# A change to a kernel

A Trainium2 kernel in raw Bass. Each change is traced through the code before it is run; then its result is given, and at the end why.

## The inputs

From the reference program:

~~~python
kernel_name = 'mk_dlrm_tower_d1_rec_r8_4d5736'
~~~

The reference program's inputs, by name, type and shape:

~~~text
dense_ctx: float32 [512, 16]
ids: int32 [512, 32]
tbl_0: float32 [1250, 256]
tbl_1: float32 [1000, 256]
tbl_2: float32 [1000, 256]
tbl_3: float32 [1250, 256]
tbl_4: float32 [1250, 256]
tbl_5: float32 [1000, 256]
tbl_6: float32 [1000, 256]
tbl_7: float32 [12500, 256]
tbl_8: float32 [1000, 256]
tbl_9: float32 [1000, 256]
tbl_10: float32 [1250, 256]
tbl_11: float32 [12500, 256]
tbl_12: float32 [1000, 256]
tbl_13: float32 [1000, 256]
tbl_14: float32 [1250, 256]
tbl_15: float32 [1000, 256]
tbl_16: float32 [1250, 256]
tbl_17: float32 [1250, 256]
tbl_18: float32 [12500, 256]
tbl_19: float32 [1000, 256]
tbl_20: float32 [1000, 256]
tbl_21: float32 [1250, 256]
tbl_22: float32 [1250, 256]
tbl_23: float32 [1000, 256]
tbl_24: float32 [1000, 256]
tbl_25: float32 [1000, 256]
tbl_26: float32 [12500, 256]
tbl_27: float32 [1000, 256]
tbl_28: float32 [12500, 256]
tbl_29: float32 [1250, 256]
tbl_30: float32 [12500, 256]
tbl_31: float32 [1250, 256]
W_top1: float32 [512, 512]
b_top1: float32 [512]
W_top2: float32 [512, 256]
b_top2: float32 [256]
W_top3: float32 [256, 1]
~~~

## The kernel

This version passes the check below.

~~~python
from contextlib import ExitStack
import concourse.bass as bass
from concourse import mybir
P = 128
F = 32
D = 256
B = 512
DENSE = 16
H1, H2 = 512, 256
KD = D // P
FH = 4
HOT_ROWS = 1000
HP, HC = 125, 8
HH = HC // 2
UNIT = 32
FS = P // UNIT
SLOTS = F // FS
PAIRS = SLOTS // 2
TILE = 128
TILES = B // TILE
UNITS = TILE // UNIT
HOT_B = B - TILE
EX = P // F
GROUPS = UNIT // EX
QJ = F // EX
N1, N2 = H1 // P, H2 // P
HI, LO = 0, 1
def dlrm_program(nc, tables, row_ids, row_base, hot_ids, hot_row_number, dense_t, identity,
                 w1, w1_dense, b1, w2, b2, w3, y):
    f32, f32r, i32 = mybir.dt.float32, mybir.dt.float32r, mybir.dt.int32
    ACT = mybir.ActivationFunctionType
    ALU = mybir.AluOpType
    with ExitStack() as ctx:
        def sb(name, shape, dt=f32):
            return ctx.enter_context(nc.sbuf_tensor(name, shape, dt))
        def ps(name, shape):
            return ctx.enter_context(nc.psum_tensor(name, shape, f32))
        def sem(name):
            return ctx.enter_context(nc.semaphore(name))
        ids_sb = sb("ids_sb", [P, TILES * UNITS * SLOTS], i32)
        base_sb = sb("base_sb", [P, TILES * UNITS * SLOTS], i32)
        row_idx = sb("row_idx", [P, TILES * UNITS * SLOTS], i32)
        tile_idx = sb("tile_idx", [P, UNITS * SLOTS], i32)
        hot_ids_sb = sb("hot_ids_sb", [HP, FH, HOT_B], i32)
        hot_row_sb = sb("hot_row_sb", [HP, HC])
        one_hot = sb("one_hot", [HP, 2, HC, HOT_B], f32r)
        hot_table = sb("hot_table", [HP, 2, 2, HC, D], f32r)
        hot_t = sb("hot_t", [P, KD, HOT_B, FH])
        ident = sb("ident", [P, P])
        emb = sb("emb", [P, UNITS * SLOTS, D])
        emb_t = sb("emb_t", [P, 2, 2, KD, UNIT, F], f32r)
        feat = sb("feat", [P, QJ, B])
        dense_sb = sb("dense_sb", [DENSE, B])
        w1_sb = sb("w1_sb", [P, QJ, H1])
        w1_dense_sb = sb("w1_dense_sb", [DENSE, H1])
        w2_sb = sb("w2_sb", [P, N1, H2])
        w3_sb = sb("w3_sb", [P, N2])
        b1_sb = sb("b1_sb", [P, N1])
        b2_sb = sb("b2_sb", [P, N2])
        h1 = sb("h1", [P, N1, TILE])
        h2 = sb("h2", [P, N2, TILE])
        y_sb = sb("y_sb", [1, B])
        def staged(f, half):
            words = HH * D
            place = w1_sb[0:HP, :, :].rearrange("p a b -> p (a b)")
            return place[:, (f % 2 * 2 + half) * words:(f % 2 * 2 + half + 1) * words]
        def hot_part(f, half, part):
            return hot_table[:, f % 2, part, half * HH:(half + 1) * HH, :].rearrange("p k d -> p (k d)")
        tr_ps = [ps(f"tr_ps{i}", [P, KD, UNIT, 2 * FS]) for i in range(2)]
        dots_ps = ps("dots_ps", [P, GROUPS, 2, P])
        top_ps = [ps(f"top_ps{i}", [P, 4, TILE]) for i in range(2)]
        def hot_ps(c):
            return top_ps[c][:, 0:HOT_B // TILE, :].rearrange("p a b -> p (a b)")
        ids_loaded = sem("ids_loaded")
        hot_row_loaded = sem("hot_row_loaded")
        hot_ids_loaded = [sem(f"hot_ids_loaded{f}") for f in range(FH)]
        table_loaded = [[sem(f"table_loaded{f}_{half}") for half in range(2)] for f in range(FH)]
        ident_loaded = sem("ident_loaded")
        biases_loaded = sem("biases_loaded")
        weights_loaded = sem("weights_loaded")
        idx_based = sem("idx_based")
        idx_ready = sem("idx_ready")
        units_begun = sem("units_begun")
        gathered = [[sem(f"gathered{u}_{p}") for p in range(PAIRS)] for u in range(UNITS)]
        one_hot_ready = sem("one_hot_ready")
        hi_split = sem("hi_split")
        lo_split = sem("lo_split")
        hot_done = sem("hot_done")
        hot_copied = sem("hot_copied")
        transposed = sem("transposed")
        pair_hi = sem("pair_hi")
        pair_lo = sem("pair_lo")
        hot_hi = sem("hot_hi")
        hot_lo = sem("hot_lo")
        dots_done = sem("dots_done")
        hi_lo_out = sem("hi_lo_out")
        extracted = sem("extracted")
        l1_done = sem("l1_done")
        h1_ready = sem("h1_ready")
        l2_done = sem("l2_done")
        h2_ready = sem("h2_ready")
        l3_done = sem("l3_done")
        y_ready = sem("y_ready")
        y_stored = sem("y_stored")
        WEIGHT_LOADS = 4 + QJ
        block = ctx.enter_context(nc.Block())
        @block.sync
        def _(sp):
            sp.dma_start(ids_sb[:], row_ids).then_inc(ids_loaded, 16)
            sp.dma_start(base_sb[:], row_base).then_inc(ids_loaded, 16)
            sp.dma_start(hot_row_sb[:], hot_row_number).then_inc(hot_row_loaded, 16)
            for f in range(FH):
                if f < 2:
                    sp.dma_start(hot_ids_sb[:, f, :], hot_ids[f].partition_broadcast(HP)).then_inc(hot_ids_loaded[f], 16)
            for f in range(FH):
                if f >= 2:
                    sp.dma_start(hot_ids_sb[:, f, :], hot_ids[f].partition_broadcast(HP)).then_inc(hot_ids_loaded[f], 16)
                    sp.wait_ge(lo_split, 2 * (f - 1))
                first_row = tables.shape[0] - (FH - f) * HOT_ROWS
                table = tables[first_row:first_row + HOT_ROWS, :].rearrange("(p h k) d -> h p (k d)", h=2, k=HH)
                for half in range(2):
                    if f > 0:
                        sp.wait_ge(transposed, (f - 1) * PAIRS + half + 2)
                    sp.dma_start(staged(f, half), table[half]).then_inc(table_loaded[f][half], 16)
                if f == 0:
                    sp.dma_start(ident[:], identity).then_inc(ident_loaded, 16)
            sp.dma_start(dense_sb[:], dense_t).then_inc(weights_loaded, 16)
            sp.dma_start(w1_dense_sb[:], w1_dense).then_inc(weights_loaded, 16)
            sp.dma_start(w2_sb[:], w2).then_inc(weights_loaded, 16)
            sp.dma_start(w3_sb[:], w3).then_inc(weights_loaded, 16)
            sp.dma_start(b1_sb[:], b1).then_inc(biases_loaded, 16)
            sp.dma_start(b2_sb[:], b2).then_inc(biases_loaded, 16)
            sp.wait_ge(lo_split, 2 * FH)
            for j in range(QJ):
                sp.wait_ge(transposed, (UNITS - 1) * PAIRS + 1 + j // 2)
                sp.dma_start(w1_sb[:, j, :], w1[:, j, :]).then_inc(weights_loaded, 16)
            sp.wait_ge(y_ready, TILES)
            sp.dma_start(y, y_sb[:]).then_inc(y_stored, 16)
            sp.wait_ge(y_stored, 16)
        @block.gpsimd
        def _(pool):
            def gather_tile(t, t_first):
                for u in range(UNITS):
                    pool.wait_ge(idx_ready, t * UNITS + u + 1)
                    if not t_first:
                        pool.wait_ge(transposed, ((t - 1) * UNITS + u + 1) * PAIRS)
                    pool.sem_inc(units_begun, 1)
                    for s in range(SLOTS if t_first else SLOTS - 1):
                        slot = u * SLOTS + s
                        nc.gpsimd.indirect_dma_start(
                            emb[:, slot, :], None, tables,
                            bass.IndirectOffsetOnAxis(tile_idx[:, slot:slot + 1], 0),
                        ).then_inc(gathered[u][s // 2], 16)
            gather_tile(0, True)
            for t in range(1, TILES):
                gather_tile(t, False)
        @block.tensor
        def _(pe):
            def select_hot(f, c):
                if c == 0:
                    pe.wait_ge(one_hot_ready, f + 1)
                if f > 0:
                    pe.wait_ge(hot_copied, (f - 1) * KD + c + 1)
                for half in range(2):
                    if c == 0:
                        pe.wait_ge(lo_split, 2 * f + half + 1)
                    for part in (HI, LO):
                        for k in range(half * HH, (half + 1) * HH):
                            last = nc.tensor.matmul(hot_ps(c), hot_table[:, f % 2, part, k, c * P:(c + 1) * P],
                                                    one_hot[:, f % 2, k, :], start=(part == HI and k == 0),
                                                    stop=(part == LO and k == HC - 1))
                last.then_inc(hot_done, 1)
            def transpose_pair(t, u, p, t_first=False):
                if p < PAIRS - 1:
                    pe.wait_ge(gathered[u][p], 32 * t + 32)
                else:
                    pe.wait_ge(gathered[u][p], 16 * t + 32)
                if not (t_first and u == 0 and p < 2):
                    pe.wait_ge(pair_lo, (t * UNITS + u) * PAIRS + p - 1)
                slots = (2 * p, 2 * p + 1) if p < PAIRS - 1 or t_first else (2 * p,)
                for s in slots:
                    for c in range(KD):
                        last = nc.tensor.transpose(tr_ps[p % 2][:, c, :, (s % 2) * FS:(s % 2 + 1) * FS],
                                                   emb[:, u * SLOTS + s, c * P:(c + 1) * P], ident[:])
                last.then_inc(transposed, 1)
            def products(n, u, hot=True):
                pe.wait_ge(pair_lo, (n + 1) * PAIRS)
                if hot:
                    pe.wait_ge(hot_lo, n - UNITS + 1)
                if not (isinstance(n, int) and n == 0):
                    pe.wait_ge(extracted, n)
                for g in range(GROUPS):
                    for c in range(KD):
                        group = emb_t[:, u % 2, :, c, g * EX:(g + 1) * EX, :].rearrange("p a e f -> p a (e f)")
                        last = nc.tensor.matmul(dots_ps[:, g, :, :], group[:, HI, :], group,
                                                start=(c == 0), stop=(c == KD - 1))
                last.then_inc(dots_done, 1)
            def layer1_dense(t, m, start):
                return nc.tensor.matmul(top_ps[m % 2][:, m // 2, :], w1_dense_sb[:, m * P:(m + 1) * P],
                                        dense_sb[:, t * TILE:(t + 1) * TILE], start=start, stop=not start)
            def layer1(t, m, dense_before=False):
                if m == 0:
                    pe.wait_ge(weights_loaded, WEIGHT_LOADS * 16)
                    pe.wait_ge(extracted, (t + 1) * UNITS)
                if m >= 2:
                    pe.wait_ge(h1_ready, t * N1 + m - 1)
                out = top_ps[m % 2][:, m // 2, :]
                for j in range(QJ):
                    nc.tensor.matmul(out, w1_sb[:, j, m * P:(m + 1) * P], feat[:, j, t * TILE:(t + 1) * TILE],
                                     start=(j == 0), stop=False)
                last = layer1_dense(t, m, False)
                last.then_inc(l1_done, 1)
            def layer2(t):
                pe.wait_ge(h1_ready, (t + 1) * N1)
                for m in range(N2):
                    for k in range(N1):
                        last = nc.tensor.matmul(top_ps[m % 2][:, 2, :], w2_sb[:, k, m * P:(m + 1) * P],
                                                h1[:, k, :], start=(k == 0), stop=(k == N1 - 1))
                    last.then_inc(l2_done, 1)
            def layer3(t):
                pe.wait_ge(h2_ready, (t + 1) * N2)
                for k in range(N2):
                    last = nc.tensor.matmul(top_ps[0][0:1, 3, :], w3_sb[:, k:k + 1], h2[:, k, :],
                                            start=(k == 0), stop=(k == N2 - 1))
                last.then_inc(l3_done, 1)
            def first_tile():
                for u in range(UNITS):
                    transpose_pair(0, u, 0, True)
                    transpose_pair(0, u, 1, True)
                    if u > 0:
                        products(u - 1, u - 1, False)
                    select_hot(u, 0)
                    transpose_pair(0, u, 2, True)
                    transpose_pair(0, u, 3, True)
                    select_hot(u, 1)
            def unit(t, u, hot_before=True):
                transpose_pair(t, u, 0)
                transpose_pair(t, u, 1)
                products(t * UNITS + u - 1, (u - 1) % UNITS, hot_before)
                if u == 1:
                    layer1(t - 1, 0)
                if u == 2:
                    layer1(t - 1, 2)
                if u == 3:
                    layer2(t - 1)
                transpose_pair(t, u, 2)
                transpose_pair(t, u, 3)
                if u == 1:
                    layer1(t - 1, 1)
                if u == 2:
                    layer1(t - 1, 3)
                if u == 3:
                    layer3(t - 1)
            pe.wait_ge(ident_loaded, 16)
            first_tile()
            unit(1, 0, False)
            for u in range(1, UNITS):
                unit(1, u)
            for t in range(2, TILES):
                for u in range(UNITS):
                    unit(t, u)
            products(TILES * UNITS - 1, UNITS - 1)
            for m in range(N1):
                layer1(TILES - 1, m)
            layer2(TILES - 1)
            layer3(TILES - 1)
        def blocks_out(part, t, u, e):
            for q in range(EX):
                src = dots_ps[e * F:(e + 1) * F, :, part, e * F + q * QJ:e * F + (q + 1) * QJ]
                dst = feat[q * F:(q + 1) * F, :, t * TILE + u * UNIT:t * TILE + (u + 1) * UNIT]
                yield dst.rearrange("i j (g e) -> i g j e", e=EX)[:, :, :, e], src
        def pair_copies(part, u, p, t_first):
            n = 2 * FS if p < PAIRS - 1 or t_first else FS
            dst = emb_t[:, u % 2, part, :, :, 2 * p * FS:2 * p * FS + n]
            return dst.rearrange("p c e f -> p (c e) f"), tr_ps[p % 2][:, :, :, 0:n].rearrange("p c e f -> p (c e) f")
        def hot_view(part, u):
            return emb_t[:, u % 2, part, :, :, F - FH:F]
        def hot_unit(t, u):
            return hot_t[:, :, (t - 1) * TILE + u * UNIT:(t - 1) * TILE + (u + 1) * UNIT, :]
        @block.scalar
        def _(act):
            def split_table(f):
                for half in range(2):
                    act.wait_ge(table_loaded[f][half], 16)
                    if f >= 2 and half == 0:
                        act.wait_ge(hot_done, (f - 1) * KD)
                    nc.scalar.copy(hot_part(f, half, HI), staged(f, half)).then_inc(hi_split, 1)
            def copy_hot(f, c):
                act.wait_ge(hot_done, f * KD + c + 1)
                nc.scalar.copy(hot_t[:, c, :, f], hot_ps(c)).then_inc(hot_copied, 1)
            def hi_pair(t, u, p, t_first=False):
                act.wait_ge(transposed, (t * UNITS + u) * PAIRS + p + 1)
                dst, src = pair_copies(HI, u, p, t_first)
                nc.scalar.copy(dst, src).then_inc(pair_hi, 1)
            def hi_hot(t, u):
                nc.scalar.copy(hot_view(HI, u), hot_unit(t, u)).then_inc(hot_hi, 1)
            def extract(n, t, u):
                act.wait_ge(dots_done, n + 1)
                for e in range(EX):
                    for dst, src in blocks_out(LO, t, u, e):
                        last = nc.scalar.copy(dst, src)
                    last.then_inc(hi_lo_out, 1)
            def relu1(t, m):
                act.wait_ge(l1_done, t * N1 + m + 1)
                nc.scalar.activation(h1[:, m, :], top_ps[m % 2][:, m // 2, :], ACT.Relu,
                                     bias=b1_sb[:, m:m + 1]).then_inc(h1_ready, 1)
            def relu2(t):
                for m in range(N2):
                    act.wait_ge(l2_done, t * N2 + m + 1)
                    nc.scalar.activation(h2[:, m, :], top_ps[m % 2][:, 2, :], ACT.Relu,
                                         bias=b2_sb[:, m:m + 1]).then_inc(h2_ready, 1)
            def copy_y(t):
                act.wait_ge(l3_done, t + 1)
                nc.scalar.copy(y_sb[:, t * TILE:(t + 1) * TILE], top_ps[0][0:1, 3, :]).then_inc(y_ready, 1)
            def first_tile():
                for u in range(UNITS):
                    hi_pair(0, u, 0, True)
                    if u == 0:
                        split_table(0)
                    hi_pair(0, u, 1, True)
                    if u > 0:
                        extract(u - 1, 0, u - 1)
                    copy_hot(u, 0)
                    hi_pair(0, u, 2, True)
                    hi_pair(0, u, 3, True)
                    if u < UNITS - 1:
                        split_table(u + 1)
                    copy_hot(u, 1)
            def unit(t, u):
                hi_pair(t, u, 0)
                hi_pair(t, u, 1)
                hi_hot(t, u)
                if u == 0:
                    hi_pair(t, u, 2)
                    hi_pair(t, u, 3)
                extract(t * UNITS + u - 1, t if u > 0 else t - 1, (u - 1) % UNITS)
                if u == 1:
                    relu1(t - 1, 0)
                if u == 2:
                    relu1(t - 1, 2)
                if u == 3:
                    relu2(t - 1)
                if u > 0:
                    hi_pair(t, u, 2)
                    hi_pair(t, u, 3)
                if u == 1:
                    relu1(t - 1, 1)
                if u == 2:
                    relu1(t - 1, 3)
                if u == 3:
                    copy_y(t - 1)
            first_tile()
            act.wait_ge(hot_copied, FH * KD)
            act.wait_ge(biases_loaded, 32)
            for t in range(1, TILES):
                for u in range(UNITS):
                    unit(t, u)
            extract(TILES * UNITS - 1, TILES - 1, UNITS - 1)
            for m in range(N1):
                relu1(TILES - 1, m)
            relu2(TILES - 1)
            copy_y(TILES - 1)
        @block.vector
        def _(dve):
            def refill_indices(t, u):
                nc.vector.tensor_copy(tile_idx[:, u * SLOTS:(u + 1) * SLOTS],
                                      row_idx[:, (t * UNITS + u) * SLOTS:(t * UNITS + u + 1) * SLOTS]).then_inc(idx_ready, 1)
            def build_one_hot(f):
                dve.wait_ge(hot_ids_loaded[f], 16)
                if f >= 2:
                    dve.wait_ge(hot_done, (f - 1) * KD)
                for k in range(HC):
                    last = nc.vector.tensor_scalar(one_hot[:, f % 2, k, :], hot_ids_sb[:, f, :],
                                                   hot_row_sb[:, k:k + 1], None, ALU.is_equal)
                last.then_inc(one_hot_ready, 1)
            def split_table(f):
                for half in range(2):
                    dve.wait_ge(hi_split, 2 * f + half + 1)
                    nc.vector.tensor_tensor(hot_part(f, half, LO), staged(f, half),
                                            hot_part(f, half, HI).bitcast(f32), ALU.subtract).then_inc(lo_split, 1)
            def lo_pair(t, u, p, t_first=False):
                dve.wait_ge(pair_hi, (t * UNITS + u) * PAIRS + p + 1)
                dst, src = pair_copies(LO, u, p, t_first)
                hi, _ = pair_copies(HI, u, p, t_first)
                nc.vector.tensor_tensor(dst, src, hi.bitcast(f32), ALU.subtract).then_inc(pair_lo, 1)
            def lo_hot(t, u):
                dve.wait_ge(hot_hi, (t - 1) * UNITS + u + 1)
                nc.vector.tensor_tensor(hot_view(LO, u), hot_unit(t, u), hot_view(HI, u).bitcast(f32),
                                        ALU.subtract).then_inc(hot_lo, 1)
            def extract(n, t, u):
                for e in range(EX):
                    dve.wait_ge(hi_lo_out, n * EX + e + 1)
                    for dst, src in blocks_out(HI, t, u, e):
                        last = nc.vector.scalar_tensor_tensor(out=dst, in0=src, scalar=0.5, in1=dst,
                                                              op0=ALU.mult, op1=ALU.add)
                last.then_inc(extracted, 1)
            def unit(t, u, more):
                lo_pair(t, u, 0)
                lo_pair(t, u, 1)
                lo_hot(t, u)
                if u > 0:
                    extract(t * UNITS + u - 1, t, u - 1)
                lo_pair(t, u, 2)
                lo_pair(t, u, 3)
                if u == 0:
                    extract(t * UNITS - 1, t - 1, UNITS - 1)
                if more:
                    refill_indices(t + 1, u)
            def first_tile():
                for u in range(UNITS):
                    lo_pair(0, u, 0, True)
                    if u == 0:
                        split_table(0)
                    lo_pair(0, u, 1, True)
                    if u > 0:
                        extract(u - 1, 0, u - 1)
                    lo_pair(0, u, 2, True)
                    lo_pair(0, u, 3, True)
                    refill_indices(1, u)
                    if u < UNITS - 1:
                        split_table(u + 1)
                    if u + 2 < FH:
                        build_one_hot(u + 2)
            dve.wait_ge(ids_loaded, 32)
            nc.vector.tensor_tensor(row_idx[:], ids_sb[:], base_sb[:], ALU.add).then_inc(idx_based, 1)
            dve.wait_ge(idx_based, 1)
            for u in range(UNITS):
                refill_indices(0, u)
            dve.wait_ge(hot_row_loaded, 16)
            build_one_hot(0)
            build_one_hot(1)
            first_tile()
            for t in range(1, TILES - 1):
                for u in range(UNITS):
                    unit(t, u, True)
            for u in range(UNITS):
                unit(TILES - 1, u, False)
            extract(TILES * UNITS - 1, TILES - 1, UNITS - 1)
def kernel(**inputs):
    import numpy as np
    import concourse.bacc as bacc
    from concourse.bass_utils import run_bass_kernel_spmd
    tables = [np.asarray(inputs[f"tbl_{f}"]) for f in range(F)]
    hot = [f for f in range(F) if tables[f].shape[0] == HOT_ROWS][:FH]
    order = [f for f in range(F) if f not in hot] + hot
    ids = np.asarray(inputs["ids"])
    row_ids = ids[:, order].reshape(TILES * UNITS, UNIT, SLOTS, FS).transpose(1, 3, 0, 2).reshape(P, -1)
    starts = np.cumsum([0] + [tables[f].shape[0] for f in order[:-1]]).astype(np.int32)
    row_base = np.broadcast_to(starts.reshape(SLOTS, FS).T[None, :, None, :], (UNIT, FS, TILES * UNITS, SLOTS))
    w_top1 = np.asarray(inputs["W_top1"])
    pairs = F * (F - 1) // 2
    slot = np.argsort(order)
    w1 = np.zeros((EX, F, QJ, H1), w_top1.dtype)
    for a, b in (np.triu_indices(F, k=1), np.triu_indices(F, k=1)[::-1]):
        w1[slot[b] // QJ, slot[a], slot[b] % QJ] = w_top1[:pairs]
    def chunks(w, n):
        return np.asarray(w).reshape(n, P, -1).transpose(1, 0, 2)
    arrays = {
        "tables": np.concatenate([tables[f] for f in order], axis=0),
        "row_ids": row_ids,
        "row_base": row_base.reshape(P, -1),
        "hot_ids": ids[TILE:, hot].T,
        "hot_row_number": np.arange(HOT_ROWS, dtype=np.float32).reshape(HP, HC),
        "dense_t": np.asarray(inputs["dense_ctx"]).T,
        "identity": np.eye(P, dtype=np.float32),
        "w1": w1.reshape(P, QJ, H1),
        "w1_dense": w_top1[pairs:],
        "b1": chunks(inputs["b_top1"], N1)[:, :, 0],
        "w2": chunks(inputs["W_top2"], N1),
        "b2": chunks(inputs["b_top2"], N2)[:, :, 0],
        "w3": chunks(inputs["W_top3"], N2)[:, :, 0],
    }
    arrays = {name: np.ascontiguousarray(a) for name, a in arrays.items()}
    nc = bacc.Bacc("TRN2", target_bir_lowering=False, num_devices=1)
    aps = {name: nc.dram_tensor(name, a.shape, mybir.dt.from_np(a.dtype), kind="ExternalInput").ap()
           for name, a in arrays.items()}
    y = nc.dram_tensor("y", (1, B), mybir.dt.float32, kind="ExternalOutput").ap()
    dlrm_program(nc, y=y, **aps)
    result = run_bass_kernel_spmd(nc, [arrays], core_ids=[0])
    return result.results[0]["y"].reshape(B, 1)
~~~

## The check

Each version is built for the chip and then run in the instruction-level simulator with its race detector on. The run must end, and the outputs must be finite and agree with the reference within bounds. A version can fail by a data race, a semaphore race, a deadlock, NaN or inf, wrong values, a read of memory that it has not written, or a refusal by the build. The simulator fills memory that was never written with NaN and refuses most reads of bytes that still belong to an earlier tile. The race detector takes semaphore waits and drains, with what follows from them, as order. Queue order serves between TensorE's matmuls and transposes, except in the row-tile case below; on another engine it does not order a compute instruction's write after an earlier compute instruction's read, whatever the distance. It also counts as data races, when nothing orders them, two engines on one PSUM bank and 32-partition quadrant, reads included; two matmuls from different row tiles of one tiling mode into one bank and quadrant; and two Pool instructions in which different Q7 cores both read or both write the same 16 partitions, the cores being counted from each operand's start partition. A wait on an engine's compute instruction covers its earlier compute instructions. Most reads of SBUF or PSUM bytes last written under another tensor's name are refused, padding included.

## Change 1, to the kernel above

~~~diff
--- before.py
+++ after.py
@@ -40,7 +40,6 @@
         ids_sb = sb("ids_sb", [P, TILES * UNITS * SLOTS], i32)
         base_sb = sb("base_sb", [P, TILES * UNITS * SLOTS], i32)
         row_idx = sb("row_idx", [P, TILES * UNITS * SLOTS], i32)
-        tile_idx = sb("tile_idx", [P, UNITS * SLOTS], i32)
         hot_ids_sb = sb("hot_ids_sb", [HP, FH, HOT_B], i32)
         hot_row_sb = sb("hot_row_sb", [HP, HC])
         one_hot = sb("one_hot", [HP, 2, HC, HOT_B], f32r)
@@ -79,8 +78,6 @@
         biases_loaded = sem("biases_loaded")
         weights_loaded = sem("weights_loaded")
         idx_based = sem("idx_based")
-        idx_ready = sem("idx_ready")
-        units_begun = sem("units_begun")
         gathered = [[sem(f"gathered{u}_{p}") for p in range(PAIRS)] for u in range(UNITS)]
         one_hot_ready = sem("one_hot_ready")
         hi_split = sem("hi_split")
@@ -107,7 +104,6 @@
         @block.sync
         def _(sp):
             sp.dma_start(ids_sb[:], row_ids).then_inc(ids_loaded, 16)
-            sp.dma_start(base_sb[:], row_base).then_inc(ids_loaded, 16)
             sp.dma_start(hot_row_sb[:], hot_row_number).then_inc(hot_row_loaded, 16)
             for f in range(FH):
                 if f < 2:
@@ -139,30 +135,25 @@
             sp.wait_ge(y_stored, 16)
         @block.gpsimd
         def _(pool):
-            def gather_tile(t, t_first):
-                for u in range(UNITS):
-                    pool.wait_ge(idx_ready, t * UNITS + u + 1)
-                    if not t_first:
+            pool.wait_ge(idx_based, 1)
+            for t in range(TILES):
+                for u in range(UNITS):
+                    if t > 0:
                         pool.wait_ge(transposed, ((t - 1) * UNITS + u + 1) * PAIRS)
-                    pool.sem_inc(units_begun, 1)
-                    for s in range(SLOTS if t_first else SLOTS - 1):
-                        slot = u * SLOTS + s
+                    for s in range(SLOTS if t == 0 else SLOTS - 1):
+                        column = (t * UNITS + u) * SLOTS + s
                         nc.gpsimd.indirect_dma_start(
-                            emb[:, slot, :], None, tables,
-                            bass.IndirectOffsetOnAxis(tile_idx[:, slot:slot + 1], 0),
+                            emb[:, u * SLOTS + s, :], None, tables,
+                            bass.IndirectOffsetOnAxis(row_idx[:, column:column + 1], 0),
                         ).then_inc(gathered[u][s // 2], 16)
-            gather_tile(0, True)
-            for t in range(1, TILES):
-                gather_tile(t, False)
         @block.tensor
         def _(pe):
             def select_hot(f, c):
-                if c == 0:
-                    pe.wait_ge(one_hot_ready, f + 1)
                 if f > 0:
                     pe.wait_ge(hot_copied, (f - 1) * KD + c + 1)
                 for half in range(2):
                     if c == 0:
+                        pe.wait_ge(one_hot_ready, 2 * f + half + 1)
                         pe.wait_ge(lo_split, 2 * f + half + 1)
                     for part in (HI, LO):
                         for k in range(half * HH, (half + 1) * HH):
@@ -183,43 +174,48 @@
                         last = nc.tensor.transpose(tr_ps[p % 2][:, c, :, (s % 2) * FS:(s % 2 + 1) * FS],
                                                    emb[:, u * SLOTS + s, c * P:(c + 1) * P], ident[:])
                 last.then_inc(transposed, 1)
-            def products(n, u, hot=True):
+            def products(n):
                 pe.wait_ge(pair_lo, (n + 1) * PAIRS)
-                if hot:
+                if n >= UNITS:
                     pe.wait_ge(hot_lo, n - UNITS + 1)
-                if not (isinstance(n, int) and n == 0):
+                if n > 0:
                     pe.wait_ge(extracted, n)
                 for g in range(GROUPS):
                     for c in range(KD):
-                        group = emb_t[:, u % 2, :, c, g * EX:(g + 1) * EX, :].rearrange("p a e f -> p a (e f)")
+                        group = emb_t[:, n % 2, :, c, g * EX:(g + 1) * EX, :].rearrange("p a e f -> p a (e f)")
                         last = nc.tensor.matmul(dots_ps[:, g, :, :], group[:, HI, :], group,
                                                 start=(c == 0), stop=(c == KD - 1))
                 last.then_inc(dots_done, 1)
-            def layer1_dense(t, m, start):
-                return nc.tensor.matmul(top_ps[m % 2][:, m // 2, :], w1_dense_sb[:, m * P:(m + 1) * P],
-                                        dense_sb[:, t * TILE:(t + 1) * TILE], start=start, stop=not start)
+            def layer1_dense(t, m):
+                if t == 0 and m == 0:
+                    pe.wait_ge(weights_loaded, WEIGHT_LOADS * 16)
+                if t > 0 and m == 0:
+                    pe.wait_ge(y_ready, t)
+                nc.tensor.matmul(top_ps[m % 2][:, m // 2, :], w1_dense_sb[:, m * P:(m + 1) * P],
+                                 dense_sb[:, t * TILE:(t + 1) * TILE], start=True, stop=False)
             def layer1(t, m, dense_before=False):
-                if m == 0:
-                    pe.wait_ge(weights_loaded, WEIGHT_LOADS * 16)
-                    pe.wait_ge(extracted, (t + 1) * UNITS)
+                out = top_ps[m % 2][:, m // 2, :]
                 if m >= 2:
                     pe.wait_ge(h1_ready, t * N1 + m - 1)
-                out = top_ps[m % 2][:, m // 2, :]
+                if not dense_before:
+                    layer1_dense(t, m)
+                if m == 0:
+                    pe.wait_ge(extracted, (t + 1) * UNITS)
                 for j in range(QJ):
-                    nc.tensor.matmul(out, w1_sb[:, j, m * P:(m + 1) * P], feat[:, j, t * TILE:(t + 1) * TILE],
-                                     start=(j == 0), stop=False)
-                last = layer1_dense(t, m, False)
+                    last = nc.tensor.matmul(out, w1_sb[:, j, m * P:(m + 1) * P], feat[:, j, t * TILE:(t + 1) * TILE],
+                                            start=False, stop=(j == QJ - 1))
                 last.then_inc(l1_done, 1)
             def layer2(t):
-                pe.wait_ge(h1_ready, (t + 1) * N1)
                 for m in range(N2):
                     for k in range(N1):
+                        if m == 0:
+                            pe.wait_ge(h1_ready, t * N1 + k + 1)
                         last = nc.tensor.matmul(top_ps[m % 2][:, 2, :], w2_sb[:, k, m * P:(m + 1) * P],
                                                 h1[:, k, :], start=(k == 0), stop=(k == N1 - 1))
                     last.then_inc(l2_done, 1)
             def layer3(t):
-                pe.wait_ge(h2_ready, (t + 1) * N2)
                 for k in range(N2):
+                    pe.wait_ge(h2_ready, t * N2 + k + 1)
                     last = nc.tensor.matmul(top_ps[0][0:1, 3, :], w3_sb[:, k:k + 1], h2[:, k, :],
                                             start=(k == 0), stop=(k == N2 - 1))
                 last.then_inc(l3_done, 1)
@@ -228,15 +224,16 @@
                     transpose_pair(0, u, 0, True)
                     transpose_pair(0, u, 1, True)
                     if u > 0:
-                        products(u - 1, u - 1, False)
+                        products(u - 1)
                     select_hot(u, 0)
                     transpose_pair(0, u, 2, True)
                     transpose_pair(0, u, 3, True)
-                    select_hot(u, 1)
-            def unit(t, u, hot_before=True):
+                    if u < UNITS - 1:
+                        select_hot(u, 1)
+            def unit(t, u):
                 transpose_pair(t, u, 0)
                 transpose_pair(t, u, 1)
-                products(t * UNITS + u - 1, (u - 1) % UNITS, hot_before)
+                products(t * UNITS + u - 1)
                 if u == 1:
                     layer1(t - 1, 0)
                 if u == 2:
@@ -245,6 +242,8 @@
                     layer2(t - 1)
                 transpose_pair(t, u, 2)
                 transpose_pair(t, u, 3)
+                if t == 1 and u == 0:
+                    select_hot(FH - 1, 1)
                 if u == 1:
                     layer1(t - 1, 1)
                 if u == 2:
@@ -253,15 +252,14 @@
                     layer3(t - 1)
             pe.wait_ge(ident_loaded, 16)
             first_tile()
-            unit(1, 0, False)
-            for u in range(1, UNITS):
-                unit(1, u)
-            for t in range(2, TILES):
+            for t in range(1, TILES):
                 for u in range(UNITS):
                     unit(t, u)
-            products(TILES * UNITS - 1, UNITS - 1)
+            products(TILES * UNITS - 1)
+            for m in range(2):
+                layer1_dense(TILES - 1, m)
             for m in range(N1):
-                layer1(TILES - 1, m)
+                layer1(TILES - 1, m, m < 2)
             layer2(TILES - 1)
             layer3(TILES - 1)
         def blocks_out(part, t, u, e):
@@ -279,6 +277,7 @@
             return hot_t[:, :, (t - 1) * TILE + u * UNIT:(t - 1) * TILE + (u + 1) * UNIT, :]
         @block.scalar
         def _(act):
+            act.dma_start(base_sb[:], row_base).then_inc(ids_loaded, 16)
             def split_table(f):
                 for half in range(2):
                     act.wait_ge(table_loaded[f][half], 16)
@@ -325,15 +324,17 @@
                     hi_pair(0, u, 3, True)
                     if u < UNITS - 1:
                         split_table(u + 1)
-                    copy_hot(u, 1)
+                        copy_hot(u, 1)
             def unit(t, u):
                 hi_pair(t, u, 0)
                 hi_pair(t, u, 1)
-                hi_hot(t, u)
                 if u == 0:
                     hi_pair(t, u, 2)
                     hi_pair(t, u, 3)
                 extract(t * UNITS + u - 1, t if u > 0 else t - 1, (u - 1) % UNITS)
+                if t == 1 and u == 0:
+                    copy_hot(FH - 1, 1)
+                    act.wait_ge(hot_copied, FH * KD)
                 if u == 1:
                     relu1(t - 1, 0)
                 if u == 2:
@@ -343,6 +344,7 @@
                 if u > 0:
                     hi_pair(t, u, 2)
                     hi_pair(t, u, 3)
+                hi_hot(t, u)
                 if u == 1:
                     relu1(t - 1, 1)
                 if u == 2:
@@ -350,7 +352,6 @@
                 if u == 3:
                     copy_y(t - 1)
             first_tile()
-            act.wait_ge(hot_copied, FH * KD)
             act.wait_ge(biases_loaded, 32)
             for t in range(1, TILES):
                 for u in range(UNITS):
@@ -362,14 +363,12 @@
             copy_y(TILES - 1)
         @block.vector
         def _(dve):
-            def refill_indices(t, u):
-                nc.vector.tensor_copy(tile_idx[:, u * SLOTS:(u + 1) * SLOTS],
-                                      row_idx[:, (t * UNITS + u) * SLOTS:(t * UNITS + u + 1) * SLOTS]).then_inc(idx_ready, 1)
-            def build_one_hot(f):
-                dve.wait_ge(hot_ids_loaded[f], 16)
-                if f >= 2:
-                    dve.wait_ge(hot_done, (f - 1) * KD)
-                for k in range(HC):
+            def build_one_hot(f, half):
+                if half == 0:
+                    dve.wait_ge(hot_ids_loaded[f], 16)
+                    if f >= 2:
+                        dve.wait_ge(hot_done, (f - 1) * KD)
+                for k in range(half * HH, (half + 1) * HH):
                     last = nc.vector.tensor_scalar(one_hot[:, f % 2, k, :], hot_ids_sb[:, f, :],
                                                    hot_row_sb[:, k:k + 1], None, ALU.is_equal)
                 last.then_inc(one_hot_ready, 1)
@@ -394,18 +393,16 @@
                         last = nc.vector.scalar_tensor_tensor(out=dst, in0=src, scalar=0.5, in1=dst,
                                                               op0=ALU.mult, op1=ALU.add)
                 last.then_inc(extracted, 1)
-            def unit(t, u, more):
+            def unit(t, u):
                 lo_pair(t, u, 0)
                 lo_pair(t, u, 1)
-                lo_hot(t, u)
                 if u > 0:
                     extract(t * UNITS + u - 1, t, u - 1)
                 lo_pair(t, u, 2)
                 lo_pair(t, u, 3)
                 if u == 0:
                     extract(t * UNITS - 1, t - 1, UNITS - 1)
-                if more:
-                    refill_indices(t + 1, u)
+                lo_hot(t, u)
             def first_tile():
                 for u in range(UNITS):
                     lo_pair(0, u, 0, True)
@@ -414,27 +411,23 @@
                     lo_pair(0, u, 1, True)
                     if u > 0:
                         extract(u - 1, 0, u - 1)
+                    if 2 <= u + 1 < FH:
+                        build_one_hot(u + 1, 0)
                     lo_pair(0, u, 2, True)
                     lo_pair(0, u, 3, True)
-                    refill_indices(1, u)
-                    if u < UNITS - 1:
+                    if u + 1 < FH:
                         split_table(u + 1)
-                    if u + 2 < FH:
-                        build_one_hot(u + 2)
+                    if 2 <= u + 1 < FH:
+                        build_one_hot(u + 1, 1)
             dve.wait_ge(ids_loaded, 32)
             nc.vector.tensor_tensor(row_idx[:], ids_sb[:], base_sb[:], ALU.add).then_inc(idx_based, 1)
-            dve.wait_ge(idx_based, 1)
-            for u in range(UNITS):
-                refill_indices(0, u)
             dve.wait_ge(hot_row_loaded, 16)
-            build_one_hot(0)
-            build_one_hot(1)
+            for f, half in ((0, 0), (0, 1), (1, 0), (1, 1)):
+                build_one_hot(f, half)
             first_tile()
-            for t in range(1, TILES - 1):
-                for u in range(UNITS):
-                    unit(t, u, True)
-            for u in range(UNITS):
-                unit(TILES - 1, u, False)
+            for t in range(1, TILES):
+                for u in range(UNITS):
+                    unit(t, u)
             extract(TILES * UNITS - 1, TILES - 1, UNITS - 1)
 def kernel(**inputs):
     import numpy as np
~~~

### Trace

1. Hunks in order.
- `tile_idx`, `idx_ready` and `units_begun` go. Gathers index `row_idx` directly after one `idx_based` wait.
- The `base_sb` load moves from the SP queue to the ACT queue, same semaphore `ids_loaded`.
- `select_hot` waits on `one_hot_ready` per half. `build_one_hot` is split in halves.
- `products` derives `u` and `hot` from `n`.
- `layer1_dense` becomes the opener (`start=True`) of each layer 1 group, with a new `y_ready` wait. The `j` matmuls become `start=False`.
- `layer2` and `layer3` wait per `k` on `h1_ready` and `h2_ready`.
- `select_hot(3, 1)` and `copy_hot(3, 1)` move into unit (1,0). `hi_hot` and `lo_hot` move later in a unit.
- For the last tile, two dense matmuls go ahead of `layer1`.

2. Do the gathers read written indices? DVE waits `ids_loaded` 32, which both loads together must fill, whichever queue issues them. It then adds into `row_idx` with `.then_inc(idx_based, 1)`, and Pool waits `idx_based` 1. Column (3*4+3)*8+6 = 126 is the last used of 128. `row_idx` is never rewritten, so no overwrite can race. `emb` reuse keeps `transposed` >= ((t-1)*4+u+1)*4. Closed.

3. One-hot halves. The increments run (0,0),(0,1),(1,0),(1,1), then f=2 in trip u=1 and f=3 in trip u=2, so value 2f+half+1 identifies one build. Overwriting slot f%2 waits `hot_done` >= (f-1)*2: f=2 waits 2 and f=3 waits 4, and `select_hot(f-2, 1)` supplies that. The second half follows the same wait on DVE. Could DVE deadlock at u=1, before `lo_pair(0,1,2)`? It needs `hot_done` 2 from PE trip 0 and `hot_ids_loaded[2]`, which SP issues after `transposed` 3. Both come earlier. For f=3, SP needs `transposed` 7, which is pair 2 of unit 1, also earlier than DVE's u=2. No cycle.

4. The moved hot column. PE trip 3 does `select_hot(3,0)`. Unit (1,0) then runs its transposes, `products(3)`, and `select_hot(3,1)`, which waits `hot_copied` >= 6, one_hot already at 8. ACT in unit (1,0) runs its four pairs, `extract(3)`, then `copy_hot(3,1)` waiting `hot_done` 8, then `hot_copied` 8, then `hi_hot(1,0)`. DVE does four pairs, `extract(3)`, then `lo_hot`. PE's pair 3 waits `pair_lo` 18, which DVE reaches without the hot work. The chain moves.

5. Is `top_ps[1]` free when `layer1(0,1)` opens it? That call follows `transpose_pair(1,1,2)`, which waits `pair_lo` 21. That depends on `pair_hi` 21, which is ACT work after `copy_hot(3,1)` and its wait. For `top_ps[0]`, `copy_hot(3,0)` precedes ACT's hi pairs of unit (0,3), which PE waited on. Ordered.

6. `hi_hot` late in the unit: `emb_t[u % 2]` was last read by `products(n-2)`. ACT has passed `dots_done` for n-1 in `extract` before it. `products(n)` waits `hot_lo` n-3, and DVE emits `lo_hot` in unit order; for n=4 that is 1. This holds.

7. Dense opener. `top_ps[i]` is [128,4,128] f32, 2048 bytes per partition, one bank. `start=True` clears the written bits of the whole bank; the Trainium skill's PSUM page says the data stay. Are two groups ever open in one bank? In the loop each group closes before the next. At the end, the dense m=0 goes to bank 0 and m=1 to bank 1, and m=2 opens bank 0 only after group m=0 closed. So sums are kept. The reuse wait `y_ready` >= t comes after `copy_y(t-1)`, and `relu2(t-1)` reads of both banks are earlier on ACT. `y_ready` 3 for the last tile comes from unit (3,3), which is issued before. No deadlock.

8. `layer1` at m=2 waits `h1_ready` 4t+1 (bank 0 read by `relu1(t,0)`), and m=3 waits 4t+2 (bank 1 read by `relu1(t,1)`). Both waits stand before the dense matmul. Fine.

9. `layer2` now: for m=0 the wait is `pe.wait_ge(h1_ready, t * N1 + k + 1)` and the destination is `top_ps[0][:, 2, :]`. Group m=2 of layer 1 lies in `top_ps[0][:, 1, :]`, the same bank and all four quadrants. `relu1(t, 2)` reads it and increments to 4t+3. Can the k=0 matmul start while that read is unfinished?

10. In the loop: `layer2(t-1)` runs in unit (t,3) after `transpose_pair(t,3,1)`, which waits `pair_lo` (4t+3)*4, i.e. pair 3 of unit (t,2). ACT does that hi pair after `relu1(t-1, 2)`. So bank 0 is ordered there. `relu1(t-1,3)` reads bank 1, and m=1 starts only after the k=3 wait, value 4t for that tile. Safe for tiles 0 to 2.

11. Last tile, t=3. PE order: `layer1(3,0)`, (3,1), (3,2) waiting `h1_ready` 13, (3,3) waiting 14, then `layer2(3)`. Its k=0 waits 13 and k=1 waits 14, both already passed. Value 15, from `relu1(3,2)`, is first required at k=2. Nothing else lies between: no transposes, no `pair_lo`, and `extracted` 16 precedes every `relu1` of this tile. So the k=0 and k=1 matmuls write bank 0 with no order after ACT's read in `relu1(3,2)`, which waits only `l1_done` 15. In practice `layer1(3,3)`'s nine matmuls separate them in time, yet elapsed time is not a wait. The PSUM page has two engines on one bank and quadrant collide even on different columns, and the check counts it as a data race.

12. `layer3` for completeness: k=0 waits h2 of m=0, whose read of `top_ps[0]` is done; m=1 reads `top_ps[1]`. h2 chunk k is ready by its own wait. Closed.

13. Weighing: the values look right, no cycle and no unwritten read was found. The single fault is the missing order between `relu1(3, 2)` reading bank 0 and the first two matmuls of `layer2(3)` writing it. It is absent from the wait graph on every schedule, so a report of a PSUM bank race is expected. The remaining doubt is whether the detector reports the pair despite the gap in time.

Verdict before the run: it fails with a data race (chance of passing: 10 in 100).

### Result

The version failed with a data race.

~~~text
PsumBankConflict: PSUM bank conflict (core 0): PE WRITE(top_ps0) and the earlier Activation READ(top_ps0) both use PSUM bank 6, partitions 0-31, and nothing orders them: the earlier instruction is Activation instruction #373 and engine PE is only synchronized with Activation instructions through #372.
Prior Instruction I-1996 : ACT Activation wait:S[l1_done]>=15 out=[dt.float32@h1_set+256:[[512, 128], [1, 128]]] in=[dt.float32@top_ps0_set+128:[[512, 128], [1, 128]], dt.float32@b1_sb_set+2:[[4, 128], [1, 1]], 1, 0] func=ActivationFunctionType.Relu  update:S[h1_ready]++1
Current Instruction I-1483 :  PE Matmult wait:S[h1_ready]>=13 out=[dt.float32@top_ps0_set+256:[[512, 128], [1, 128]]] in=[dt.float32@h1_set:[[512, 128], [1, 128]], dt.float32@w2_sb_set:[[1024, 128], [1, 128]]] start_tensor_calc=True stop_tensor_calc=False tile_size=(128, 128) tile_position=(0, 0) 
~~~

## Trying a fix

Step 11 found it: PE's matmul with `h1_ready` >= 13 writes `top_ps0`, bank 6, while Activation instruction #373, the `relu1(3, 2)` that waits `l1_done` >= 15, may still read it. The first `layer2` matmul needs `h1_ready` 15; only k=3 may wait further, for 16.

~~~diff
--- before.py
+++ after.py
@@ -210,5 +210,5 @@
                     for k in range(N1):
                         if m == 0:
-                            pe.wait_ge(h1_ready, t * N1 + k + 1)
+                            pe.wait_ge(h1_ready, t * N1 + max(k + 1, N1 - 1))
                         last = nc.tensor.matmul(top_ps[m % 2][:, 2, :], w2_sb[:, k, m * P:(m + 1) * P],
                                                 h1[:, k, :], start=(k == 0), stop=(k == N1 - 1))
~~~

With t=3 the waits at m=0 become 15, 15, 15 and 16, so `relu1(3, 2)` has finished with bank 0 before its first write, and `relu1(3, 3)` with bank 1 before m=1. `layer3` starts after its bank's `relu2` read, so it has no such gap. Value 15 needs only `l1_done` 15, issued before `layer2(3)`, so no cycle arises. Sums and storage are unchanged; the remaining risk is a fault that this one hid. Chance of passing: 93 in 100.

The patched version passed the check.

The run confirms that a first wait for `h1_ready` 15 removes the reported conflict and leaves no other fault that the check finds; the patched version was not run on a chip. The patch cures the fault. It gives up the start of the k=0 and k=1 matmuls before `relu1(3, 2)` ends, on the last tile alone, since the `pair_lo` wait of step 10 already orders tiles 0 to 2, and keeps the separate wait at k=3. The code shows no other place to mend.

## Why change 1 failed

The rule is the check's and that of the Trainium skill's PSUM page: two engines on one bank and quadrant collide, even at disjoint columns. Before the change, `pe.wait_ge(h1_ready, (t + 1) * N1)` covered both the `h1` chunks and the output's bank. If the accesses overlapped, a chip would raise `PSUM_COLLISION`. The nine matmuls of `layer1(3, 3)` likely keep them apart in time, but that is not run, so harm is unsettled.

The trace in hindsight. The forecast before the first run was right. Step 11 decided it, and the message confirms it for the k=0 matmul. Step 10's ordering for tiles 0 to 2 holds on a recount, so the patched version's stronger wait matters on the last tile. Step 5 is loose: on ACT `copy_hot(3, 0)` precedes hi pairs 2 and 3 of unit (0, 3), not pairs 0 and 1; `products(3)` waits `pair_lo` 16, so its conclusion holds. The result settles step 13's doubt: the detector does report the pair despite the matmuls in between.

To carry over. When a wait before a group of matmuls is split per operand chunk, check also which other engine's reads or writes in the output's PSUM bank and quadrants the old wait covered, and do so for the tail, where no interleaved work supplies the order.
